# A change to a kernel

A Trainium2 kernel in raw Bass. Each change is traced through the code before it is run; then its result is given, and at the end why.

## The inputs

From the reference program:

~~~python
kernel_name = 'mk_flamingo_gated_d1_seqx_r4_1efb4c'
~~~

The reference program's inputs, by name, type and shape:

~~~text
x: float32 [8, 256, 512]
ctx_512: float32 [8, 256, 128]
g_xattn: float32 [1]
g_ffn: float32 [1]
L0_xattn_q_norm_w: float32 [512]
L0_xattn_k_norm_w: float32 [128]
L0_xattn_w_out: float32 [512, 512]
L0_ffn_A: float32 [64, 16, 512]
L0_ffn_B: float32 [64, 512, 16]
L0_ffn_W: float32 [512, 512]
L0_ffn_bias: float32 [512]
~~~

## The kernel

This version passes the check below. Parts that the changes do not touch are left out, as marked.

~~~python
import numpy as np
import concourse.bass as bass
from concourse import mybir
from contextlib import ExitStack
F32 = mybir.dt.float32
F32R = mybir.dt.float32r
BF16 = mybir.dt.bfloat16
ALU = mybir.AluOpType
ACT = mybir.ActivationFunctionType
AX = mybir.AxisListType
P = 128
BATCHES, SEQ, DIM = 8, 256, 512
TILES = SEQ // P
HEADS, KV = 16, 4
HD = DIM // HEADS
GROUP = HEADS // KV
CTX = KV * HD
CHUNKS = DIM // P
ADAPTERS, RANK, TOPK = 64, 16, 4
PER_CHUNK = P // RANK
ROUTES = ADAPTERS // PER_CHUNK
EPS = 1e-5
SCALE = HD ** -0.5
NEG = -1e30
LOWEST = -3.0e38
SHIFT_ROW = 3 * HD
CONST_COLS = {}
# ... lines 28 to 32 left out
N_CONST = _at
N_KEPT = CONST_COLS["mask"][1]
BANKS = 6
def _unit_order():
    u = [("F", "yT", 0), ("F", "yT", 1)]
    for v in range(4):
        u += [("A", "scores", 4 * v + k) for k in range(4)] + [("F", "vecs", v)]
    u += [("A", "maxT", 0), ("F", "ssq", 0), ("F", "normT", 0)]
    u += [("A", "st", n) for n in range(4)]
    u += [("F", "maskT", 0)] + [("A", "st", n) for n in range(4, 6)]
    u += [("F", "spread", v) for v in range(4)] + [("A", "st", n) for n in range(6, 12)]
    u += [("A", "pv", 0), ("A", "pv", 1), ("N", "qkT", 0), ("N", "qkT", 1), ("N", "qkT", 2), ("F", "vsum", 0)]
    u += [("A", "pv", 2), ("A", "pv", 3), ("A", "proj", 0), ("A", "proj", 1)]
    return u
UNITS = _unit_order()
PLACE = {(kind, n): at for at, (_, kind, n) in enumerate(UNITS)}
def bank_of(kind, n):
    return PLACE[(kind, n)] % BANKS
def held_before(kind, n, here, before):
    at = PLACE[(kind, n)]
    for k in range(at - 1, -1, -1):
        if k % BANKS == at % BANKS and UNITS[k][0] in here:
            return (*UNITS[k], 0)
    for k in range(len(UNITS) - 1, -1, -1):
        if k % BANKS == at % BANKS and UNITS[k][0] in before:
            return (*UNITS[k], 1)
    return None
def build(nc, a):
    ctx = ExitStack()
    with ctx:
        def sb(name, shape, dt=F32):
            return ctx.enter_context(nc.sbuf_tensor(name, [P, *shape], dt))
        def sem(name):
            return ctx.enter_context(nc.semaphore(name))
# ... lines 67 to 80 left out
        x_next = sb("x_next", [TILES, DIM])
# ... lines 82 to 85 left out
        q_cos = sb("q_cos", [TILES, DIM])
        q_sin = sb("q_sin", [TILES, DIM])
# ... lines 88 to 99 left out
        roped = sb("roped", [TILES, DIM])
# ... lines 101 to 103 left out
        aggr = sb("aggr", [TILES, 2])
        k_stats = sb("k_stats", [TILES, 6])
        k_aggr = sb("k_aggr", [TILES, 2])
        rms = sb("rms", [2, TILES])
# ... lines 108 to 120 left out
        k_hi, k_lo = roped[:, 0, 0:SEQ], roped[:, 0, SEQ:2 * SEQ]
# ... lines 122 to 134 left out
        stage = [x_out[:, :, :].rearrange("p a b -> p (a b)"),
                 spread[:, :, :].rearrange("p a b -> p (a b)").bitcast(F32),
                 *(nc.alloc_sbuf_tensor_at(f"in_yT_{k}", [P, PIECE], F32, offset=y_arena + 4 * PIECE * k)[:, :]
                   for k in range(2)),
                 *(probs1[:, g, :, :].rearrange("p k c -> p (k c)") for g in range(1, KV))]
        banks = [ctx.enter_context(nc.psum_tensor(f"bank{k}", [P, 512], F32)) for k in range(BANKS)]
        acc = [ctx.enter_context(nc.psum_tensor(f"acc{t}", [P, 512], F32)) for t in range(TILES)]
        def bank(kind, n):
            return banks[bank_of(kind, n)]
        PER = dict(
# ... lines 145 to 154 left out
        ONCE = ("const_loaded", "trig_loaded", "expand_loaded", "vectors_loaded", "gates_loaded", "w_hi_done",
                "w_lo_by_pool", "w_lo_by_dve", *(f"w{s}_loaded" for s in range(len(stage))), "tables", "gated", "constants", "expand_ready", "fills", "exponents")
        S = {k: sem(k) for k in (*PER, *ONCE)}
        def wait(eng, name, batch, done=None):
            eng.wait_ge(S[name], PER[name] * batch + (PER[name] if done is None else done))
        def settled_wait(eng, name, batch, done=None):
            value = PER[name] * batch + (PER[name] if done is None else done)
            if not isinstance(batch, int):
                value = eng.compute_val(value)
                eng.wait_ge(S[name], 1)
            eng.wait_ge(S[name], value)
        def split_lo(eng, c):
            s = c % len(stage)
            eng.wait_ge(S["w_hi_done"], c + 1)
            ins = eng.tensor_tensor(w_part(w_lo, c), stage[s], w_part(w_hi, c).bitcast(F32), ALU.subtract)
            if c == X_OUT_LAST:
                ins.then_inc(S["x_out_free"], 32)
            else:
                ins.then_inc(S["w_lo_by_pool" if c in LO_BY_POOL else "w_lo_by_dve"], 1)
        def wait_split(eng, c):
            if c == X_OUT_LAST:
                eng.wait_ge(S["x_out_free"], 32)
            elif c in LO_BY_POOL:
                eng.wait_ge(S["w_lo_by_pool"], LO_BY_POOL.index(c) + 1)
            else:
                eng.wait_ge(S["w_lo_by_dve"], LO_BY_DVE.index(c) + 1)
        def wait_all_split(eng):
            eng.wait_ge(S["x_out_free"], 32)
            eng.wait_ge(S["w_lo_by_pool"], len(LO_BY_POOL) - 1)
            eng.wait_ge(S["w_lo_by_dve"], len(LO_BY_DVE))
        READ = {"yT": lambda n: ("yT_lo_ready", n + 1), "scores": lambda n: ("maxed", 2 * n + 2),
                "vecs": lambda n: ("vecs_ready", n + 1), "ssq": lambda n: ("ssqT_ready", 1),
# ... lines 187 to 192 left out
        AHEAD = {"A": 0, "F": -1, "N": 1}
        def tile_of(u):
            return (u, 0, 0) if u < KV else ((u - KV) // 2, 1 - (u - KV) % 2, 1)
        def chain(eng, name, batch):
            count = [0]
            def did(ins, last=False):
                count[0] += 1
                assert count[0] <= PER[name]
                ins.then_inc(S[name], 1)
            def settle():
                wait(eng, name, batch, count[0])
            return did, settle
        def halves(ap, s):
            return ap.rearrange("p (g n s d) -> p g n s d", g=KV, s=2, d=HD // 2)[:, :, :, s, :]
        def run(eng, step):
            step(-1, "NX", "")
            step(0, "ANX", "N")
            with eng.Fori(1, BATCHES - 2) as i:
                step(i, "FANX", "AN")
            step(BATCHES - 2, "FAN", "FAN")
            step(BATCHES - 1, "FA", "FAN")
            step(BATCHES, "F", "FA")
        block = ctx.enter_context(nc.Block())
        @block.sync
        def _(sp):
            def load_values(b):
                sp.dma_start(values[:, :, :], a["ctx"][b].rearrange("(t p) c -> p t c", p=P)
                             ).then_inc(S["values_loaded"], 16)
            def load_res(b):
                sp.dma_start(x_res[:, :, :], a["x"][b].rearrange("(t p) c -> p t c", p=P)
                             ).then_inc(S["res_loaded"], 16)
            def step(i, here, before):
# ... lines 225 to 247 left out
                if "N" in here:
                    wait(sp, "qk_lo_ready", i + 1)
                    for g in range(KV):
                        rows = slice(g * HD, (g + 1) * HD)
# ... lines 252 to 264 left out
        def _(pe):
            def step(i, here, before):
                def take(kind, n, implied=None):
                    held = held_before(kind, n, here, before)
                    if held:
                        stage_, k, m, ago = held
                        name, count = READ[k](m)
                        if name != implied:
                            wait(pe, name, i + AHEAD[stage_] - ago, count)
                    return bank(kind, n)
                def products(out, terms, name, first=True, last=True):
                    for k, (l, r) in enumerate(terms):
                        ins = nc.tensor.matmul(out, l, r, start=(first and k == 0),
                                               stop=(last and k == len(terms) - 1), skip_group_check=True)
                    if name:
                        ins.then_inc(S[name], 1)
                f, n = i - 1, i + 1
                def y_transposed(t):
                    wait(pe, "y_ready", f, t + 1)
                    ps = take("yT", t)
                    for c in range(CHUNKS):
                        ins = nc.tensor.transpose(ps[:, c * P:(c + 1) * P], scratch[:, t, c * P:(c + 1) * P], ident)
                    ins.then_inc(S["yT_done"], 1)
                def scores(u):
                    if u in (0, 2, 4, 6):
                        wait(pe, f"stacked{u // 2}", i)
                    ps = take("scores", u)
                    t = u // (HEADS // 2)
                    for k in range(2):
                        h = 2 * (u % (HEADS // 2)) + k
                        ins = nc.tensor.matmul(ps[:, k * SEQ:(k + 1) * SEQ],
                                               q_stack[0:SHIFT_ROW, h, t * P:(t + 1) * P],
                                               k_stack[0:SHIFT_ROW, h // GROUP, :], start=True, stop=True)
                    ins.then_inc(S["scores_done"], 1)
                def adapter_vecs(v):
# ... lines 300 to 302 left out
                    for k in range(2):
# ... lines 304 to 307 left out
                        products(out, terms[:2 * CHUNKS], None, last=False)
                        if v == 0 and k == 0:
                            wait(pe, "yT_lo_ready", f)
                        products(out, terms[2 * CHUNKS:], "vecs_done" if k else None, first=False)
                def squared_norms():
                    wait(pe, "squared", f)
                    ps = take("ssq", 0)
                    for parity in range(2):
                        for q in range(4):
                            ins = nc.tensor.matmul(ps[q * HD:(q + 1) * HD, 0:SEQ],
                                                   pick[:, parity * HD:(parity + 1) * HD],
                                                   squares[:, 2 * q + parity, :], start=(parity == 0),
                                                   stop=(parity == 1), skip_group_check=True)
                    ins.then_inc(S["ssq_done"], 1)
                def norms_transposed():
                    wait(pe, "ssqT_ready", f)
                    ps = take("normT", 0)
                    for t in range(TILES):
                        ins = nc.tensor.transpose(ps[:, t * P:(t + 1) * P], ssqT[:, t * P:(t + 1) * P], ident)
                    ins.then_inc(S["normT_done"], 1)
                def maxima_transposed():
                    wait(pe, "maxed", i)
                    ps = take("maxT", 0)
                    nc.tensor.transpose(ps[0:TILES * HEADS, 0:P], maxima[:, :], ident).then_inc(S["maxT_done"], 1)
                def base(t, start, end):
                    toks = slice(t * P, (t + 1) * P)
                    terms = [(y[:, c, toks], w[:, c, :]) for y, w in
                             ((yT_hi, w_hi["w"]), (yT_lo, w_hi["w"]), (yT_hi, w_lo["w"])) for c in range(CHUNKS)]
                    products(acc[t][:, :], terms[start:end], None, first=(start == 0), last=False)
                def scores_T(u):
                    if u == 0:
                        wait(pe, "shift_stacked", i)
                    ps = take("st", u)
                    g, kb, t = tile_of(u)
                    nc.tensor.matmul(ps[:, :], k_stack[0:SHIFT_ROW + 1, g, kb * P:(kb + 1) * P],
                                     q_stack[0:SHIFT_ROW + 1, g * GROUP:(g + 1) * GROUP, t * P:(t + 1) * P],
                                     start=True, stop=True).then_inc(S["st_done"], 1)
                def mask_transposed():
                    wait(pe, "routed", f)
                    ps = take("maskT", 0)[:, :].bitcast(BF16)
                    for t in range(TILES):
                        ins = nc.tensor.transpose(ps[:, t * P:(t + 1) * P], chosen[:, t, :], ident_bf[:, :])
                    ins.then_inc(S["maskT_done"], 1)
                def mask_spread(v):
                    if v == 0:
                        wait(pe, "chosenT_ready", f)
                    ps = take("spread", v)
                    for k in range(2):
                        ins = nc.tensor.matmul(ps[:, k * SEQ:(k + 1) * SEQ], expand[:, 2 * v + k, :], chosenT[:, :],
                                               start=True, stop=True)
                    ins.then_inc(S["spread_done"], 1)
                def attend(u):
                    t, with_values = u // 2, u % 2
                    if u == 0:
                        wait(pe, "values_loaded", i)
                    if not with_values:
                        wait(pe, "masked", i, 4 * (t + 1))
                        wait(pe, "exp_done", i, (4, 12)[t])
                    ps = take("pv", u)
                    for kb in range(t + 1):
                        for g in range(KV):
                            pr = probs1[:, g, kb, :] if t else probs0[:, g, :]
                            l = values[:, kb, g * HD:(g + 1) * HD] if with_values else ones[:, :]
                            ins = nc.tensor.matmul(ps[g * HD:(g + 1) * HD, :], l, pr, start=(kb == 0),
                                                   stop=(kb == t), skip_group_check=True)
                    ins.then_inc(S["pv_done"], 1)
                def chosen_sum():
                    wait(pe, "vsum_ready", f)
                    ps = take("vsum", 0)
                    nc.tensor.matmul(ps[:, 0:SEQ], spread_sum, ssqT[:, :], start=True, stop=True
                                     ).then_inc(S["vsum_done"], 1)
                def qk_transposed(u):
                    if u < TILES:
                        wait(pe, "q_roped", n, u + 1)
                    else:
                        wait(pe, "k_roped", n)
                    ps = take("qkT", u)
                    for c in range(CHUNKS if u < TILES else TILES):
                        src = roped[:, u, c * P:(c + 1) * P] if u < TILES else k_rope[:, c, :]
                        ins = nc.tensor.transpose(ps[:, c * P:(c + 1) * P], src, ident)
                    ins.then_inc(S["qkT_done"], 1)
                def project(t):
                    wait(pe, "o_hi_ready", i, t + 1)
                    ps = take("proj", t)
                    terms = [(o[:, t, c * P:(c + 1) * P], w[:, c, :]) for o, w in
                             ((o_hi, w_hi["o"]), (o_hi, w_lo["o"]), (o_lo, w_hi["o"])) for c in range(CHUNKS)]
                    products(ps[:, :], terms[:2 * CHUNKS], None, last=False)
                    wait(pe, "o_lo_ready", i, t + 1)
                    products(ps[:, :], terms[2 * CHUNKS:], "proj_done", first=False)
                def delta(t):
                    toks = slice(t * P, (t + 1) * P)
                    for k in range(2):
                        if t == 0:
                            wait(pe, "u_hi_ready", f, k + 1)
                        products(acc[t][:, :], [(u_hi[:, j, toks], w[:, j, :]) for w in (w_hi["b"], w_lo["b"])
                                                for j in range(4 * k, 4 * k + 4)], None, first=False, last=False)
                    if t == 0:
                        wait(pe, "u_lo_ready", f)
                    products(acc[t][:, :], [(u_lo[:, j, toks], w_hi["b"][:, j, :]) for j in range(ROUTES)],
                             "acc_done", first=False)
                if here == "NX":
                    pe.wait_ge(S["const_loaded"], 16)
                    pe.wait_ge(S["constants"], 1)
                    pe.wait_ge(S["fills"], 5)
                F, A, N = "F" in here, "A" in here, "N" in here
                if F:
                    y_transposed(0)
                    y_transposed(1)
                for v in range(4):
                    if A:
                        for k in range(4):
                            scores(4 * v + k)
                    if F:
                        adapter_vecs(v)
                if F:
                    base(0, 0, 4)
                if A:
                    maxima_transposed()
                if F:
                    squared_norms()
                    base(0, 4, 12)
                    norms_transposed()
                if A:
                    for u in range(4):
                        scores_T(u)
                if F:
                    base(1, 0, 4)
                    mask_transposed()
                if A:
                    for u in range(4, 6):
                        scores_T(u)
                if F:
                    for v in range(4):
                        mask_spread(v)
                    base(1, 4, 12)
                if A:
                    for u in range(6, 12):
                        scores_T(u)
                    attend(0)
                    attend(1)
                if N:
                    for u in range(3):
                        qk_transposed(u)
                if F:
                    chosen_sum()
                if A:
                    attend(2)
                    attend(3)
                if here == "ANX":
                    wait_all_split(pe)
                    pe.wait_ge(S["expand_ready"], 1)
                if A:
                    project(0)
                    project(1)
                if F:
                    delta(0)
# ... lines 464 to 466 left out
        def _(act):
            def load_x(n):
                nc.scalar.dma_start(x_next[:, :, :], a["x"][n].rearrange("(t p) c -> p t c", p=P)
                                    ).then_inc(S["x_loaded"], 16)
                nc.scalar.dma_start(ctx_next[:, :, :], a["ctx"][n].rearrange("(t p) c -> p t c", p=P)
                                    ).then_inc(S["ctx_loaded"], 16)
            def load_weights(c):
                s = c % len(stage)
                if c >= len(stage):
                    wait_split(act, c - len(stage))
                nc.scalar.dma_start(stage[s], a["weights"][c]).then_inc(S[f"w{s}_loaded"], 16)
            def split_hi(c):
                act.wait_ge(S[f"w{c % len(stage)}_loaded"], 16 * (c // len(stage) + 1))
                nc.scalar.copy(w_part(w_hi, c), stage[c % len(stage)]).then_inc(S["w_hi_done"], 1)
            def step(i, here, before):
                f, n = i - 1, i + 1
                def exponentials(u):
                    g, kb, t = tile_of(u)
                    to = probs1[:, g, kb, :] if t else probs0[:, g, :]
                    wait(act, "st_done", i, u + 1)
                    nc.scalar.activation(to, bank("st", u)[:, :], ACT.Exp).then_inc(S["exp_done"], 1)
                def quotient_hi(t):
                    wait(act, "quotient_ready", i, t + 1)
                    nc.scalar.copy(o_hi[:, t, :], scratch[:, 1, :]).then_inc(S["o_hi_ready"], 1)
                if here == "NX":
                    load_x(0)
                    act.wait_ge(S["const_loaded"], 16)
                    for c in range(len(stage)):
                        load_weights(c)
                    for c in range(3):
                        split_hi(c)
                if here == "ANX":
                    act.wait_ge(S["expand_loaded"], 16)
                    nc.scalar.copy(expand[:, :, :].rearrange("p j c -> p (j c)"), expand_f
                                   ).then_inc(S["expand_ready"], 1)
                    act.wait_ge(S["gates_loaded"], 48)
                    nc.scalar.activation(gates[:, :], gates[:, :], ACT.Tanh).then_inc(S["gated"], 1)
                    for c in range(3, len(W_PIECES)):
                        if len(stage) <= c + 4 < len(W_PIECES):
                            load_weights(c + 4)
                        split_hi(c)
                if "F" in here:
                    for t in range(TILES):
                        wait(act, "yT_done", f, t + 1)
                        nc.scalar.copy(yT_hi[:, :, t * P:(t + 1) * P],
                                       bank("yT", t)[:, :].rearrange("p (c q) -> p c q", c=CHUNKS)
                                       ).then_inc(S["yT_hi_ready"], 1)
                    for v in range(4):
                        ps = bank("vecs", v)[:, :].rearrange("p (k t) -> p k t", k=2)
                        wait(act, "vecs_done", f, v + 1)
                        nc.scalar.activation(squares[:, 2 * v:2 * v + 2, :], ps, ACT.Square).then_inc(S["squared"], 1)
                        if v == 0 and "A" in here:
                            for g in range(KV):
                                wait(act, f"stacked{g}", i)
                        nc.scalar.copy(vecs[:, 2 * v:2 * v + 2, :], ps).then_inc(S["vecs_ready"], 1)
                if "A" in here:
                    wait(act, "maxT_done", i)
                    nc.scalar.mul(minus_max[0:TILES * HEADS, :].bitcast(F32R), bank("maxT", 0)[0:TILES * HEADS, 0:P],
                                  -1.0).then_inc(S["minus_ready"], 1)
                if "F" in here:
                    wait(act, "ssq_done", f)
                    nc.scalar.copy(ssqT[:, :], bank("ssq", 0)[:, 0:SEQ]).then_inc(S["ssqT_ready"], 1)
                if "A" in here:
                    for u in range(4):
                        exponentials(u)
                if "F" in here:
                    wait(act, "maskT_done", f)
                    nc.scalar.copy(chosenT[:, :], bank("maskT", 0)[:, :].bitcast(BF16)[:, 0:SEQ]
                                   ).then_inc(S["chosenT_ready"], 1)
                if here == "ANX":
                    wait_all_split(act)
                if "A" in here:
                    for u in range(4, 6):
                        exponentials(u)
                if "F" in here:
                    for v in range(4):
                        wait(act, "spread_done", f, v + 1)
                        nc.scalar.copy(spread[:, 2 * v:2 * v + 2, :],
                                       bank("spread", v)[:, :].rearrange("p (k t) -> p k t", k=2)
                                       ).then_inc(S["spread_ready"], 1)
                if "A" in here:
                    for u in range(6, 12):
                        exponentials(u)
                if "N" in here:
                    for t in range(TILES):
                        wait(act, "qkT_done", n, t + 1)
                        if t == 0 and "F" in here:
                            wait(act, "vsum_ready", f)
                        nc.scalar.copy(q_hi[:, :, t * P:(t + 1) * P].bitcast(F32R),
                                       bank("qkT", t)[:, :].rearrange("p (c q) -> p c q", c=CHUNKS)
                                       ).then_inc(S["qk_hi_ready"], 1)
                    wait(act, "qkT_done", n)
                    nc.scalar.copy(k_hi.bitcast(F32R), bank("qkT", 2)[:, 0:SEQ]).then_inc(S["qk_hi_ready"], 1)
                if "F" in here:
                    wait(act, "vsum_done", f)
                    nc.scalar.copy(v_hi[:, :], bank("vsum", 0)[:, 0:SEQ]).then_inc(S["v_hi_ready"], 1)
                if "A" in here:
                    quotient_hi(0)
                if "X" in here:
                    wait(act, "k_roped", n)
                    load_x(n + 1)
                if "A" in here:
                    quotient_hi(1)
            run(act, step)
        @block.vector
        def _(dve):
            def tables():
                cos, sin = (trig[:, k * TILES * HD:(k + 1) * TILES * HD] for k in range(2))
                todo = []
                for heads, w, to_cos, to_sin in ((HEADS, qw_b, q_cos, q_sin), (KV, kw_b, k_cos, k_sin)):
                    hd = HD // 2
                    for t in range(TILES):
                        at = lambda ap, s: ap.rearrange("p (h s d) -> p h s d", h=heads, s=2)[:, :, s, :]
                        wide = lambda ap, s: ap[:, t * HD + s * hd:t * HD + (s + 1) * hd].unsqueeze(1).broadcast_to(
                            [P, heads, hd])
                        for s in range(2):
                            todo.append((at(to_cos[:, t, :], s), at(w, s), wide(cos, s)))
                            todo.append((at(to_sin[:, t, :], s), at(w, 1 - s), wide(sin, s)))
                for out, l, r in todo:
                    dve.tensor_tensor(out, l, r, ALU.mult).then_inc(S["tables"], 1)
                return len(todo)
            def statistics(n):
                did, settle = chain(dve, "stat_step", n)
                wait(dve, "x_loaded", n)
                for t in range(TILES):
                    did(dve.bn_stats(stats[:, t, :], x_next[:, t, :]))
                wait(dve, "ctx_loaded", n)
                for t in range(TILES):
                    did(dve.bn_stats(k_stats[:, t, :], ctx_next[:, t, :]))
                settled_wait(dve, "stat_step", n, 4)
                for t in range(TILES):
                    did(dve.bn_aggr(aggr[:, t, :], stats[:, t, :]))
                    did(dve.bn_aggr(k_aggr[:, t, :], k_stats[:, t, :]))
                settle()
                did(dve.tensor_scalar(rms[:, 0, :], aggr[:, :, 1], HD * (1.0 + EPS), HD * EPS * EPS,
                                      ALU.mult, ALU.add))
                did(dve.tensor_tensor(rms[:, 1, :], k_aggr[:, :, 0], k_aggr[:, :, 0], ALU.mult))
                settle()
                dve.scalar_tensor_tensor(out=rms[:, 1, :], in0=k_aggr[:, :, 1], scalar=EPS, in1=rms[:, 1, :],
                                         op0=ALU.add, op1=ALU.add).then_inc(S["rms_ready"], 1)
            normed, product = scratch[:, 0, :], scratch[:, 1, :]
            def rotate_queries(n, t):
                out = roped[:, t, :].rearrange("p (n g d) -> p g n d", n=GROUP, g=KV)
                heads = lambda ap: ap.rearrange("p (g n d) -> p g n d", g=KV, n=GROUP)
                if t == 0:
                    wait(dve, "rooted", n)
                dve.tensor_scalar(normed, x_next[:, t, :], aggr[:, t, 0:1], rms[:, 0, t:t + 1],
                                  ALU.subtract, ALU.mult).then_inc(S["q_step"], 1)
                wait(dve, "q_step", n, 4 * t + 1)
                dve.tensor_tensor(out, heads(normed), heads(q_cos[:, t, :]), ALU.mult).then_inc(S["q_step"], 1)
                for s in range(2):
                    dve.tensor_tensor(halves(product, s), halves(normed, 1 - s), halves(q_sin[:, t, :], s),
                                      ALU.mult).then_inc(S["q_step"], 1)
                wait(dve, "q_step", n, 4 * t + 4)
                dve.tensor_tensor(out, out, heads(product), ALU.add).then_inc(S["q_roped"], 1)
            def rotate_keys(n):
                did, settle = chain(dve, "k_step", n)
                for t in range(TILES):
                    did(dve.tensor_scalar(k_norm[:, t, :], ctx_next[:, t, :], rms[:, 1, t:t + 1], None, ALU.mult))
                settle()
                flat = lambda ap: ap[:, :, :].rearrange("p t c -> p (t c)")
                swap = lambda ap, s: ap.rearrange("p (h s d) -> p h s d", s=2, d=HD // 2)[:, :, s, :]
                did(dve.tensor_tensor(flat(k_rope), flat(k_norm), flat(k_cos), ALU.mult))
                wait(dve, "q_roped", n)
                for s in range(2):
                    did(dve.tensor_tensor(swap(product[:, 0:TILES * CTX], s), swap(flat(k_norm), 1 - s),
                                          swap(flat(k_sin), s), ALU.mult))
                settle()
                dve.tensor_tensor(flat(k_rope), flat(k_rope), product[:, 0:TILES * CTX], ALU.add
                                  ).then_inc(S["k_roped"], 1)
            def maxima_of(b, units):
                for u in units:
                    t, ps = u // (HEADS // 2), bank("scores", u)
                    settled_wait(dve, "scores_done", b, u + 1)
                    if u >= 4:
                        settled_wait(dve, "maxed", b, 2 * u - 6)
                    for k in range(2):
                        h, keys = 2 * (u % (HEADS // 2)) + k, (t + 1) * P
                        slot = probs0[:, u % 4, k * SEQ:k * SEQ + keys]
                        dve.tensor_tensor_reduce(slot, ps[:, k * SEQ:k * SEQ + keys],
                                                 mask[:, 2 * P - keys:2 * P], 1.0, LOWEST, ALU.add, ALU.max,
                                                 maxima[:, t * HEADS + h:t * HEADS + h + 1]).then_inc(S["maxed"], 1)
            def route(f):
                did, settle = chain(dve, "route_step", f)
                wait(dve, "normT_done", f)
                dve.tensor_copy(norms[:, :, 0:ADAPTERS].rearrange("p t (q a) -> p t q a", q=4),
                                bank("normT", 0)[:, 0:TILES * P].rearrange("p (t q a) -> p t q a", t=TILES, q=4
                                                                          )[:, :, :, 0:RANK]
                                ).then_inc(S["norms_taken"], 1)
                settled_wait(dve, "norms_taken", f)
                for t in range(TILES):
                    did(dve.max(top[:, t, :], norms[:, t, 0:ADAPTERS]))
                settle()
                did(dve.tensor_copy(wanted[:, :, 0:TOPK], top[:, :, 0:TOPK]))
                settled_wait(dve, "route_step", f, 3)
                for t in range(TILES):
                    did(dve.match_replace(replaced[:, t, :], wanted[:, t, :], norms[:, t, :], -2.0))
                settle()
                dve.tensor_scalar(chosen[:, :, :].rearrange("p t (q a) -> p t q a", q=4)[:, :, :, 0:RANK],
                                  replaced[:, :, 0:ADAPTERS].rearrange("p t (q a) -> p t q a", q=4),
                                  -1.5, None, ALU.is_lt).then_inc(S["routed"], 1)
            def choose(f):
                for v in range(4):
                    wait(dve, "spread_ready", f, v + 1)
                    if v == 0:
                        wait(dve, "vecs_ready", f)
                    part = vecs[:, 2 * v:2 * v + 2, :]
                    dve.tensor_tensor(part, part, spread[:, 2 * v:2 * v + 2, :], ALU.mult).then_inc(S["picked"], 1)
                wait(dve, "picked", f)
                dve.tensor_reduce(ssqT[:, :], vecs[:, :, :].rearrange("p j t -> p t j"), AX.X, ALU.add
                                  ).then_inc(S["vsum_ready"], 1)
            sums = scratch[:, 0, :]
            def inverse_sums(b, t):
                wait(dve, "pv_done", b, 2 * t + 1)
                dve.transpose(sums, bank("pv", 2 * t)[:, :]).then_inc(S["sums_taken"], 1)
                wait(dve, "sums_taken", b, t + 1)
                dve.reciprocal(inverse[:, :], sums.rearrange("p (k r) -> p k r", r=HD)[:, :, 0]
                               ).then_inc(S["norm_step"], 1)
                wait(dve, "norm_step", b, 2 * t + 1)
                dve.transpose(sums, inverse[:, :].unsqueeze(2).broadcast_to([P, DIM // HD, HD])
                              ).then_inc(S["norm_step"], 1)
            def quotient(b, t):
                wait(dve, "norm_step", b, 2 * t + 2)
                wait(dve, "pv_done", b, 2 * t + 2)
                if t:
                    wait(dve, "o_hi_ready", b, t)
                dve.tensor_tensor(scratch[:, 1, :], bank("pv", 2 * t + 1)[:, :], sums, ALU.mult
                                  ).then_inc(S["quotient_ready"], 1)
            def quotient_lo(b, t):
                wait(dve, "o_hi_ready", b, t + 1)
                dve.tensor_tensor(o_lo[:, t, :], scratch[:, 1, :], o_hi[:, t, :].bitcast(F32), ALU.subtract
                                  ).then_inc(S["o_lo_ready"], 1)
            def v_low(f):
                wait(dve, "v_hi_ready", f)
                dve.tensor_tensor(v_lo[:, :], bank("vsum", 0)[:, 0:SEQ], v_hi[:, :].bitcast(F32), ALU.subtract
                                  ).then_inc(S["v_lo_ready"], 1)
            def spread_v(f, b):
                if b is not None:
                    wait(dve, "pv_done", b)
                for k in range(2):
                    js = slice(4 * k, 4 * k + 4)
                    dve.tensor_tensor(u_hi[:, js, :], spread[:, js, :],
                                      v_hi[:, :].bitcast(F32).unsqueeze(1).broadcast_to([P, 4, SEQ]), ALU.mult
                                      ).then_inc(S["u_hi_ready"], 1)
            def low_queries(n, t):
                cols = slice(t * P, (t + 1) * P)
                wait(dve, "qk_hi_ready", n, t + 1)
                dve.tensor_tensor(q_lo[:, :, cols].bitcast(F32R),
                                  bank("qkT", t)[:, :].rearrange("p (c q) -> p c q", c=CHUNKS),
                                  q_hi[:, :, cols], ALU.subtract).then_inc(S["qk_lo_ready"], 1)
            def residual(b):
                did, settle = chain(dve, "y_step", b)
                for t in range(TILES):
                    wait(dve, "proj_done", b, t + 1)
                    if t == 0:
                        wait(dve, "res_loaded", b)
                    dve.scalar_tensor_tensor(out=x_res[:, t, :], in0=bank("proj", t)[:, :], scalar=gates[:, 0:1],
                                             in1=x_res[:, t, :], op0=ALU.mult, op1=ALU.add
                                             ).then_inc(S["x1_ready"], 1)
                    wait(dve, "x1_ready", b, t + 1)
                    did(dve.bn_stats(r_stats[:, t, :], x_res[:, t, :]))
                    settled_wait(dve, "y_step", b, 2 * t + 1)
                    did(dve.bn_aggr(r_aggr[:, t, :], r_stats[:, t, :]))
                    settle()
                    dve.tensor_scalar(r_rms[:, t:t + 1], r_aggr[:, t, 1:2], EPS, None, ALU.add
                                      ).then_inc(S["var_ready"], 1)
                    wait(dve, "y_rooted", b, t + 1)
                    dve.tensor_scalar(scratch[:, t, :], x_res[:, t, :], r_aggr[:, t, 0:1], r_rms[:, t:t + 1],
                                      ALU.subtract, ALU.mult).then_inc(S["y_ready"], 1)
            def result(f):
                wait(dve, "biased", f)
                for t in range(TILES):
                    wait(dve, "acc_done", f, t + 1)
                    dve.scalar_tensor_tensor(out=x_out[:, t, :], in0=acc[t][:, :], scalar=gates[:, 1:2],
                                             in1=x_out[:, t, :], op0=ALU.mult, op1=ALU.add
                                             ).then_inc(S["out_ready"], 1)
            def step(i, here, before):
                f, n = i - 1, i + 1
                if here == "NX":
                    dve.memset(ones[:, :], 1.0).then_inc(S["fills"], 1)
                    dve.memset(k_stack[SHIFT_ROW:SHIFT_ROW + 1, :, :].bitcast(F32), 1.0).then_inc(S["fills"], 1)
# ... lines 748 to 750 left out
                    dve.wait_ge(S["fills"], 5)
                    statistics(n)
                    dve.wait_ge(S["trig_loaded"], 16)
                    dve.wait_ge(S["vectors_loaded"], 32)
                    dve.wait_ge(S["tables"], tables())
                    dve.wait_ge(S["const_loaded"], 16)
                    dve.tensor_copy(ident_bf[:, :], ident).then_inc(S["constants"], 1)
                if "F" in here:
                    for t in range(TILES):
                        wait(dve, "yT_hi_ready", f, t + 1)
                        cols = slice(t * P, (t + 1) * P)
                        dve.tensor_tensor(yT_lo[:, :, cols],
                                          bank("yT", t)[:, :].rearrange("p (c q) -> p c q", c=CHUNKS),
                                          yT_hi[:, :, cols].bitcast(F32), ALU.subtract
                                          ).then_inc(S["yT_lo_ready"], 1)
                if "A" in here:
                    maxima_of(i, range(0, 8))
                if "N" in here and "F" in here:
                    rotate_queries(n, 0)
                if "A" in here:
                    maxima_of(i, range(8, HEADS))
                if "N" in here and "F" not in here:
                    rotate_queries(n, 0)
                if "N" in here:
                    rotate_queries(n, 1)
                    rotate_keys(n)
                if "F" in here:
                    route(f)
                    choose(f)
                if "A" in here:
                    inverse_sums(i, 0)
                    quotient(i, 0)
                if "N" in here:
                    low_queries(n, 0)
                if "A" in here:
                    quotient_lo(i, 0)
                    inverse_sums(i, 1)
                if "N" in here:
                    low_queries(n, 1)
                    wait(dve, "qk_hi_ready", n)
                    dve.tensor_tensor(k_lo.bitcast(F32R), bank("qkT", 2)[:, 0:SEQ], k_hi, ALU.subtract
                                      ).then_inc(S["qk_lo_ready"], 1)
                if "A" in here:
                    quotient(i, 1)
                if "F" in here:
                    v_low(f)
                if "A" in here:
                    quotient_lo(i, 1)
                if "F" in here:
                    spread_v(f, i if "A" in here else None)
                if here == "NX":
                    dve.wait_ge(S["gated"], 1)
                    dve.tensor_scalar(gated_bias[:, :], gated_bias[:, :], gates[:, 1:2], None, ALU.mult
                                      ).then_inc(S["gated"], 1)
                if "A" in here:
                    residual(i)
                if "X" in here:
                    statistics(n + 1)
                if here == "NX":
                    for c in LO_BY_DVE:
                        split_lo(dve, c)
                if "F" in here:
                    result(f)
            run(dve, step)
        @block.gpsimd
        def _(pool):
            def step(i, here, before):
                f, n = i - 1, i + 1
                def root(batch):
                    wait(pool, "rms_ready", batch)
                    flat = rms[:, :, :].rearrange("p a t -> p (a t)")
                    pool.tensor_tensor(flat, flat, minus_half[:, :], ALU.pow).then_inc(S["rooted"], 1)
                if here == "NX":
                    pool.memset(minus_half[:, :], -0.5).then_inc(S["exponents"], 1)
                    pool.wait_ge(S["exponents"], 1)
                if here == "NX":
                    root(0)
                    for c in LO_BY_POOL:
                        split_lo(pool, c)
                    root(1)
                if "F" in here:
# ... lines 832 to 834 left out
                    pool.tensor_tensor(x_out[:, :, :], x_res[:, :, :],
                                       gated_bias[:, :].unsqueeze(1).broadcast_to([P, TILES, DIM]), ALU.add
                                       ).then_inc(S["biased"], 1)
                if "A" in here:
                    for u in range(8):
                        t, g = u // KV, u % KV
                        block_ = (probs1[:, g, 1, :] if t else probs0[:, g, :]).rearrange("p (n q) -> p n q", n=GROUP)
                        settled_wait(pool, "exp_done", i, 5 + 2 * g if t else g + 1)
                        pool.affine_select(out=block_, in_=block_, compare_op=ALU.is_ge, fill=0.0, base=0,
                                           pattern=[[0, GROUP], [1, P]], channel_multiplier=-1
                                           ).then_inc(S["masked"], 1)
                if "F" in here:
# ... lines 847 to 849 left out
                    for k in range(2):
                        js = slice(4 * k, 4 * k + 4)
                        pool.tensor_tensor(u_lo[:, js, :], spread[:, js, :],
                                           v_lo[:, :].bitcast(F32).unsqueeze(1).broadcast_to([P, 4, SEQ]), ALU.mult
                                           ).then_inc(S["u_lo_ready"], 1)
                if "A" in here:
                    for t in range(TILES):
                        wait(pool, "var_ready", i, t + 1)
                        pool.tensor_tensor(r_rms[:, t:t + 1], r_rms[:, t:t + 1], minus_half[:, 0:1], ALU.pow
                                           ).then_inc(S["y_rooted"], 1)
                if "X" in here and here != "NX":
                    root(n + 1)
            run(pool, step)
W_PIECES = [("o", 0), ("o", 1), ("a", 0), ("a", 1), ("a", 2), ("a", 3), ("w", 0), ("w", 1),
            ("b", 0), ("b", 1), ("b", 2), ("b", 3)]
PIECE = 1024
LO_BY_POOL, LO_BY_DVE, X_OUT_LAST = (0, 1, 2, 3, 4, 7), (5, 6, 8, 9, 10, 11), 7
def w_part(w, c):
    name, k = W_PIECES[c]
    return w[name][:, :, :].rearrange("p a b -> p (a b)")[:, k * PIECE:(k + 1) * PIECE]
def constants():
    t = np.zeros((P, N_CONST), np.float32)
    def put(name, value):
        t[:, slice(*CONST_COLS[name])] = np.asarray(value, np.float32).reshape(P, -1)
    r = np.arange(P)
    put("ident", np.eye(P))
    put("spread_sum", (r[:, None] % RANK == r[None, :] % RANK) / TOPK ** 2)
    col = np.arange(HD)
    put("pick", np.stack([col[None, :] == parity * PER_CHUNK + r[:, None] // RANK for parity in range(2)], 1))
    k = np.arange(P)
    diagonal = np.where(k[None, :] <= r[:, None], 0.0, NEG)
    put("mask", np.concatenate([np.zeros((P, P)), diagonal], 1))
# ... lines 882 to 889 left out
    put("expand", r[:, None, None] == row[None, :, None] + r[None, None, :] // RANK)
    return t
def kernel(**inputs):
    import concourse.bacc as bacc
    from concourse.bass_utils import run_bass_kernel_spmd
    w_out, A, B, W = (np.asarray(inputs[k]) for k in ("L0_xattn_w_out", "L0_ffn_A", "L0_ffn_B", "L0_ffn_W"))
# ... lines 896 to 898 left out
    bt = B.transpose(0, 2, 1).reshape(ROUTES, P, DIM).transpose(1, 0, 2).reshape(P, -1)
    pieces = np.concatenate([o, at, wt, bt], 1).reshape(P, len(W_PIECES), PIECE).transpose(1, 0, 2)
    given = {
        "x": inputs["x"], "ctx": inputs["ctx_512"], "weights": pieces, "const": constants(),
# ... lines 903 to 909 left out
    for name, value in given.items():
        value = np.ascontiguousarray(value)
        arrays[f"in_{name}"] = value
        a[name] = nc.dram_tensor(f"in_{name}", value.shape, mybir.dt.from_np(value.dtype), kind="ExternalInput").ap()
    a["out"] = nc.dram_tensor("out_0", (BATCHES, SEQ, DIM), F32, kind="ExternalOutput").ap()
# ... lines 915 to 918 left out
~~~

## The check

Each version is built for the chip and then run in the instruction-level simulator with its race detector on. The run must end, and the outputs must be finite and agree with the reference within bounds. A version can fail by a data race, a semaphore race, a deadlock, NaN or inf, wrong values, a read of memory that it has not written, or a refusal by the build. The simulator fills memory that was never written with NaN and refuses most reads of bytes that still belong to an earlier tile. The race detector takes semaphore waits and drains, with what follows from them, as order. Queue order serves between TensorE's matmuls and transposes, except in the row-tile case below; on another engine it does not order a compute instruction's write after an earlier compute instruction's read, whatever the distance. It also counts as data races, when nothing orders them, two engines on one PSUM bank and 32-partition quadrant, reads included; two matmuls from different row tiles of one tiling mode into one bank and quadrant; and two Pool instructions in which different Q7 cores both read or both write the same 16 partitions, the cores being counted from each operand's start partition. A wait on an engine's compute instruction covers its earlier compute instructions. Most reads of SBUF or PSUM bytes last written under another tensor's name are refused, padding included.

## Change 1, to the kernel above

~~~diff
--- before.py
+++ after.py
@@ -330,6 +330,8 @@
                     ps = take("maxT", 0)
                     nc.tensor.transpose(ps[0:TILES * HEADS, 0:P], maxima[:, :], ident).then_inc(S["maxT_done"], 1)
                 def base(t, start, end):
+                    if start == end:
+                        return
                     toks = slice(t * P, (t + 1) * P)
                     terms = [(y[:, c, toks], w[:, c, :]) for y, w in
                              ((yT_hi, w_hi["w"]), (yT_lo, w_hi["w"]), (yT_hi, w_lo["w"])) for c in range(CHUNKS)]
@@ -427,25 +429,31 @@
                     squared_norms()
                     base(0, 4, 12)
                     norms_transposed()
+                    base(1, 0, 3)
                 if A:
                     for u in range(4):
                         scores_T(u)
                 if F:
-                    base(1, 0, 4)
+                    base(1, 3, 5)
                     mask_transposed()
                 if A:
                     for u in range(4, 6):
                         scores_T(u)
                 if F:
+                    base(1, 5, 9 if A else 5)
                     for v in range(4):
                         mask_spread(v)
-                    base(1, 4, 12)
+                    base(1, 9 if A else 5, 12)
                 if A:
                     for u in range(6, 12):
                         scores_T(u)
+                if N and not F:
+                    for u in range(3):
+                        qk_transposed(u)
+                if A:
                     attend(0)
                     attend(1)
-                if N:
+                if N and F:
                     for u in range(3):
                         qk_transposed(u)
                 if F:
@@ -502,6 +510,8 @@
                     act.wait_ge(S["gates_loaded"], 48)
                     nc.scalar.activation(gates[:, :], gates[:, :], ACT.Tanh).then_inc(S["gated"], 1)
                     for c in range(3, len(W_PIECES)):
+                        if c == 3:
+                            wait(act, "stacked1", i)
                         if len(stage) <= c + 4 < len(W_PIECES):
                             load_weights(c + 4)
                         split_hi(c)
@@ -534,7 +544,9 @@
                     nc.scalar.copy(chosenT[:, :], bank("maskT", 0)[:, :].bitcast(BF16)[:, 0:SEQ]
                                    ).then_inc(S["chosenT_ready"], 1)
                 if here == "ANX":
-                    wait_all_split(act)
+                    for c in range(len(W_PIECES)):
+                        if c % len(stage) >= 4:
+                            wait_split(act, c)
                 if "A" in here:
                     for u in range(4, 6):
                         exponentials(u)
@@ -605,20 +617,22 @@
                 dve.scalar_tensor_tensor(out=rms[:, 1, :], in0=k_aggr[:, :, 1], scalar=EPS, in1=rms[:, 1, :],
                                          op0=ALU.add, op1=ALU.add).then_inc(S["rms_ready"], 1)
             normed, product = scratch[:, 0, :], scratch[:, 1, :]
-            def rotate_queries(n, t):
+            def rotate_queries(n, t, part):
                 out = roped[:, t, :].rearrange("p (n g d) -> p g n d", n=GROUP, g=KV)
                 heads = lambda ap: ap.rearrange("p (g n d) -> p g n d", g=KV, n=GROUP)
-                if t == 0:
-                    wait(dve, "rooted", n)
-                dve.tensor_scalar(normed, x_next[:, t, :], aggr[:, t, 0:1], rms[:, 0, t:t + 1],
-                                  ALU.subtract, ALU.mult).then_inc(S["q_step"], 1)
-                wait(dve, "q_step", n, 4 * t + 1)
-                dve.tensor_tensor(out, heads(normed), heads(q_cos[:, t, :]), ALU.mult).then_inc(S["q_step"], 1)
-                for s in range(2):
-                    dve.tensor_tensor(halves(product, s), halves(normed, 1 - s), halves(q_sin[:, t, :], s),
-                                      ALU.mult).then_inc(S["q_step"], 1)
-                wait(dve, "q_step", n, 4 * t + 4)
-                dve.tensor_tensor(out, out, heads(product), ALU.add).then_inc(S["q_roped"], 1)
+                if part == 0:
+                    if t == 0:
+                        wait(dve, "rooted", n)
+                    dve.tensor_scalar(normed, x_next[:, t, :], aggr[:, t, 0:1], rms[:, 0, t:t + 1],
+                                      ALU.subtract, ALU.mult).then_inc(S["q_step"], 1)
+                    wait(dve, "q_step", n, 4 * t + 1)
+                    dve.tensor_tensor(out, heads(normed), heads(q_cos[:, t, :]), ALU.mult).then_inc(S["q_step"], 1)
+                else:
+                    for s in range(2):
+                        dve.tensor_tensor(halves(product, s), halves(normed, 1 - s), halves(q_sin[:, t, :], s),
+                                          ALU.mult).then_inc(S["q_step"], 1)
+                    wait(dve, "q_step", n, 4 * t + 4)
+                    dve.tensor_tensor(out, out, heads(product), ALU.add).then_inc(S["q_roped"], 1)
             def rotate_keys(n):
                 did, settle = chain(dve, "k_step", n)
                 for t in range(TILES):
@@ -714,6 +728,10 @@
                 dve.tensor_tensor(q_lo[:, :, cols].bitcast(F32R),
                                   bank("qkT", t)[:, :].rearrange("p (c q) -> p c q", c=CHUNKS),
                                   q_hi[:, :, cols], ALU.subtract).then_inc(S["qk_lo_ready"], 1)
+            def low_keys(n):
+                wait(dve, "qk_hi_ready", n)
+                dve.tensor_tensor(k_lo.bitcast(F32R), bank("qkT", 2)[:, 0:SEQ], k_hi, ALU.subtract
+                                  ).then_inc(S["qk_lo_ready"], 1)
             def residual(b):
                 did, settle = chain(dve, "y_step", b)
                 for t in range(TILES):
@@ -763,33 +781,47 @@
                                           bank("yT", t)[:, :].rearrange("p (c q) -> p c q", c=CHUNKS),
                                           yT_hi[:, :, cols].bitcast(F32), ALU.subtract
                                           ).then_inc(S["yT_lo_ready"], 1)
-                if "A" in here:
-                    maxima_of(i, range(0, 8))
-                if "N" in here and "F" in here:
-                    rotate_queries(n, 0)
-                if "A" in here:
+                if here == "ANX":
+                    split_lo(dve, 5)
+                    split_lo(dve, 6)
+                if "A" in here:
+                    maxima_of(i, range(0, 4))
+                    if "N" in here and "F" in here:
+                        rotate_queries(n, 0, 0)
+                    maxima_of(i, range(4, 8))
+                    if "N" in here and "F" in here:
+                        rotate_queries(n, 0, 1)
                     maxima_of(i, range(8, HEADS))
-                if "N" in here and "F" not in here:
-                    rotate_queries(n, 0)
+                if here == "ANX":
+                    split_lo(dve, 11)
                 if "N" in here:
-                    rotate_queries(n, 1)
+                    if "F" not in here:
+                        rotate_queries(n, 0, 0)
+                        rotate_queries(n, 0, 1)
+                    rotate_queries(n, 1, 0)
+                    rotate_queries(n, 1, 1)
                     rotate_keys(n)
+                if here == "ANX":
+                    for c in (8, 9, 10):
+                        split_lo(dve, c)
                 if "F" in here:
                     route(f)
                     choose(f)
+                if "N" in here and "F" not in here:
+                    low_queries(n, 0)
+                    low_queries(n, 1)
+                    low_keys(n)
                 if "A" in here:
                     inverse_sums(i, 0)
                     quotient(i, 0)
-                if "N" in here:
+                if "N" in here and "F" in here:
                     low_queries(n, 0)
                 if "A" in here:
                     quotient_lo(i, 0)
                     inverse_sums(i, 1)
-                if "N" in here:
+                if "N" in here and "F" in here:
                     low_queries(n, 1)
-                    wait(dve, "qk_hi_ready", n)
-                    dve.tensor_tensor(k_lo.bitcast(F32R), bank("qkT", 2)[:, 0:SEQ], k_hi, ALU.subtract
-                                      ).then_inc(S["qk_lo_ready"], 1)
+                    low_keys(n)
                 if "A" in here:
                     quotient(i, 1)
                 if "F" in here:
@@ -806,9 +838,6 @@
                     residual(i)
                 if "X" in here:
                     statistics(n + 1)
-                if here == "NX":
-                    for c in LO_BY_DVE:
-                        split_lo(dve, c)
                 if "F" in here:
                     result(f)
             run(dve, step)
@@ -863,7 +892,7 @@
 W_PIECES = [("o", 0), ("o", 1), ("a", 0), ("a", 1), ("a", 2), ("a", 3), ("w", 0), ("w", 1),
             ("b", 0), ("b", 1), ("b", 2), ("b", 3)]
 PIECE = 1024
-LO_BY_POOL, LO_BY_DVE, X_OUT_LAST = (0, 1, 2, 3, 4, 7), (5, 6, 8, 9, 10, 11), 7
+LO_BY_POOL, LO_BY_DVE, X_OUT_LAST = (0, 1, 2, 3, 4, 7), (5, 6, 11, 8, 9, 10), 7
 def w_part(w, c):
     name, k = W_PIECES[c]
     return w[name][:, :, :].rearrange("p a b -> p (a b)")[:, k * PIECE:(k + 1) * PIECE]
~~~

### Trace

1. The hunks in order.
   - `base` returns at once for an empty range.
   - PE re-cuts base(1) into 0..3, 3..5, 5..9, 9..12 (5..5 and 5..12 without A). Without F, the three `qk_transposed` move ahead of `attend(0)`. Touched: acc[1] and the qkT and pv banks.
   - ACT waits for `stacked1` before weight piece 3 is split.
   - ACT's `wait_all_split` becomes waits on the pieces whose stage index is at least 4.
   - `rotate_queries` is cut in two: part 0 writes `normed` and `roped[:, t]`, part 1 writes `product` and `roped`. `q_step` and `q_roped` are raised.
   - `low_keys` becomes a function.
   - On DVE, part 0 of tile 0 moves to after maxima 0..3 and part 1 to after maxima 4..7. Splits move from NX to ANX, and the low parts move earlier without F.
   - `LO_BY_DVE` becomes (5, 6, 11, 8, 9, 10).

2. base(1) terms. Middle trips give 3+2+4+3 = 12 terms; with F alone, 3+2+0+7 = 12. `first=(start == 0)` holds only for the first slice, and the empty call returns before issuing anything. Is acc[1] free earlier? `result(f-1)` ends DVE's previous step, and DVE's `yT_lo_ready` of this step comes after it. PE waits `yT_lo_ready` in `adapter_vecs(0)`, well before `base(1, 0, 3)`. That wait orders acc[1].

3. Banks for the moved transposes. Counting UNITS: st 6..11 sit at 36..41, pv0 and pv1 at 42 and 43, qkT 0..2 at 44..46, vsum at 47, pv2 and pv3 at 48 and 49, proj at 50 and 51. Modulo 6, pv0/pv1 use banks 0/1 and qkT uses 2/3/4. The holders found for qkT are st8, st9, st10, all issued earlier in both orders. Swapping qkT with pv0/pv1 shares no bank. proj0 in bank 2 still follows qkT0.

4. Order without F. In ANX, PE waits `q_roped` of batch 1. DVE produces it after maxima 0..15, needing `rooted` of batch 1, which Pool raises after splits 0..4 and 7. Nothing in that chain needs `attend`. DVE then runs `low_queries`, waiting on `qk_hi_ready`, and ACT gives that after exponentials 6..11 and `qkT_done`. PE issues all of these before `attend(0)`, so no cycle closes. Where q_hi and q_lo lie is left out. ACT's wait on all `stacked{g}` before writing `vecs` suggests overlap with vecs, which has no F user in this step.

5. Weight pieces. There are seven stages. ACT at c=3 waits `stacked1` of batch 0, fed by `qk_lo_ready` from NX; DVE in NX no longer does splits. The gate wait on DVE in NX, `dve.wait_ge(S["gated"], 1)`, is met by ACT's Tanh before the new wait. Loads 7..11 wait for splits 0..4, all Pool's. DVE split 5 needs `w_hi_done` 6, and split 11 needs 12; ACT reaches both without any DVE split. Pool split 7 needs 8, also reached. No deadlock shows here.

6. Narrowed ACT wait. Stages 4..6 are probs1 g = 1..3, used by pieces 4, 5, 6, 11. The waits become pool ≥ 5, dve ≥ 1, ≥ 2, ≥ 3. Issue order 5, 6, 11, 8, 9, 10 agrees with the new tuple. Pieces 8, 9, 10 read stages 1, 2, 3 (spread and the y arena). ACT's next write there is in step 1, after `yT_done`, and PE passed `wait_all_split(pe)` before project in step 0. That path orders them. `quotient_hi` follows `quotient_ready`, which DVE raises after splits 8..10.

7. The cut rotation within DVE. For tile 0, part 0 makes q_step 1 and 2, part 1 makes 3 and 4; the wait at `4 * t + 4` covers all four. `normed` and `product` are scratch rows that maxima does not use. scratch was last read by `y_transposed`, and DVE has passed `yT_hi_ready` for both tiles, which follows `yT_done`. Scratch is ordered.

8. What else does part 0 write? `dve.tensor_tensor(out, heads(normed), heads(q_cos[:, t, :]), ALU.mult)` with `out = roped[:, t, :]` writes all of `roped[:, 0, :]`, on 128 partitions. But `k_hi, k_lo = roped[:, 0, 0:SEQ], roped[:, 0, SEQ:2 * SEQ]` places the key halves of the current batch in exactly these bytes. Who still reads them? SP, after `wait(sp, "qk_lo_ready", i + 1)`, goes through `for g in range(KV)` with `rows = slice(g * HD, (g + 1) * HD)` and fills the stacks under `stacked{g}`. The DMA lines are left out. PE's scores(2g) needs `k_stack[..., g, :]` and waits only for `stacked{g}`, so the key rows of group g must have been copied by that count.

9. Old order, i = 1. Part 0 followed maxima 0..7, so DVE had passed `scores_done` 8. scores(6) comes after PE's `wait(pe, "stacked3", i)`, and scores 0, 2, 4 wait for stacked0, 1, 2. All four groups' copies had landed before roped was written.

10. New order, i = 1. `maxima_of(i, range(0, 4))` passes only `scores_done` 4. That covers scores(0) and scores(2), hence stacked0 and stacked1. Groups 2 and 3, rows 64..127 of k_hi and k_lo, are covered by scores(4) and scores(6), which DVE reads only afterwards. Does another wait help? `rooted` of batch 2 comes from Pool at the end of the previous step, after `rms_ready`. The yT waits lead to `y_ready` of batch 0. ACT's wait on all stacked comes before its first `vecs` copy, and DVE does not wait for `vecs_ready` until `choose`. SP issuing the group 2 copy early gives nothing, since the Trainium skill states that DMA completion is not FIFO per issuing engine and that only the full semaphore count shows the data landed. No printed line orders the group 2 and 3 source reads before this DVE write.

11. The same holds in every FANX trip (i = 1..5) and in FAN at i = 6. ANX rotates after all sixteen maxima and is safe, as is tile 1, which writes `roped[:, 1]` later.

12. Ranking. Banks, accumulation, splits and semaphore counts hold as traced. The fault is the early write of `roped[:, 0, :]` over k_hi/k_lo while stacking DMAs of groups 2 and 3 may still read. Timing may keep values right, but the detector needs order, not luck. The reservation is that the stacking DMAs are unseen; if all key rows were copied under stacked0 or stacked1, it would close. The forecast is a data race in SBUF, first at i = 1.

Verdict before the run: it fails with a data race (chance of passing: 19 in 100).

### Result

The version failed with a data race.

~~~text
RaceCondition: Single-core race (core 0)
WRITE(roped) without proper synchronization with prior op READ(roped) that updates stacked2 to 160, but this WRITE only waited on stacked2 >= 96. The prior op is SDMA packets on HWDGE queue of SP (qSPDynamicHW) engines 0,1,2,3,4,5,6,7,8,9,10,11,12,13,14,15 (#51 on engine 0).
Prior Instruction I-112 :  SP DMACopy out=[dt.float32@k_stack_set+33280:[[1024, 32], [1, 256]]] in=[dt.float32@roped_set+65536:[[1024, 32], [1, 256]]] queue=qSPDynamicHW mode=Copy oob_is_err=True cce_op=AluOpType.bypass single_packet=False ant_dge_precooked=False  update:S[stacked2]+=16
Current Instruction I-2645 : DVE TensorTensor wait:S[q_step]>=R[DVE_tmp_2642] out=[dt.float32@roped_set:[[1024, 128], [32, 4], [128, 4], [1, 32]]] in=[dt.float32@scratch_set:[[1024, 128], [1, 512]], dt.float32@q_cos_set:[[1024, 128], [1, 512]]] op=AluOpType.mult  update:S[q_step]++1
~~~

## Trying a fix

Step 10 found it: I-2645 is the `q_cos` multiply, I-112 the DMA of group 2's `k_hi` (65536 / 1024 = row 64). The write waited for `stacked2` 96, not 160. It belongs after maxima 4..7, whose scores order `stacked2` and `stacked3`; `normed` may stay early.

~~~diff
--- before.py
+++ after.py
@@ -626,7 +626,7 @@
                     dve.tensor_scalar(normed, x_next[:, t, :], aggr[:, t, 0:1], rms[:, 0, t:t + 1],
                                       ALU.subtract, ALU.mult).then_inc(S["q_step"], 1)
+                else:
                     wait(dve, "q_step", n, 4 * t + 1)
                     dve.tensor_tensor(out, heads(normed), heads(q_cos[:, t, :]), ALU.mult).then_inc(S["q_step"], 1)
-                else:
                     for s in range(2):
                         dve.tensor_tensor(halves(product, s), halves(normed, 1 - s), halves(q_sin[:, t, :], s),
~~~

Part 0 now writes only `normed`; the first write of `roped[:, 0, :]` follows `scores_done` 8, hence all four stacking groups, as before the change. The four `q_step` increments keep their order, and the waits for `4 * t + 1` and `4 * t + 4` still match. No deadlock is added. The remaining risk is a second race hidden by the first, perhaps in the moved weight splits, whose aliases partly rest on left-out lines. Chance of passing: 85 in 100.

The patched version passed the check.

The run confirms that the race is gone and no other fault shows in the check; the patched version was not run on a chip. The patch cures the fault and adds no wait. It gives up one part of the change: the `q_cos` multiply of tile 0 no longer precedes maxima 4 to 7. Waiting on DVE for `stacked2` and `stacked3` before it might be another way to mend it; that was not tried. No hunk was tested alone.

## Why change 1 failed

The rule that decides the case follows from the check: a compute instruction's write must be ordered after a DMA's earlier read of the same bytes, by waits or drains or by what follows from them. Before the change, `scores_done` 8 gave that cover for all four groups. The Trainium skill's architecture page calls unsynchronised concurrent access to the same memory a real hazard, so a chip could stack query data as keys. Whether timing hides it there is not known.

The trace in hindsight. Step 10 decided it, with the alias from step 8 and the old protection from step 9; these hold.

Steps 8, 10 and 12 rested on left-out SP lines. The message settles the doubt for group 2: the stacking DMA does read those rows of `roped` and counts on `stacked2`. Group 3 is likely exposed the same way, but the message does not name it. Step 4's remark on q_hi and vecs also leaned on left-out lines and stays a guess. The patched version passed with the moves traced in steps 2 to 6 unchanged.

To carry over. When part of a computation is moved earlier among waits, list every alias of the buffer it writes, and check that the waits already passed at the new place, with what follows from them, cover every earlier access to those bytes by a DMA or another engine, group by group, and not only the first groups.
